# A change to a kernel

A Trainium2 kernel in raw Bass. Each change is traced through the code before it is run; then its result is given, and at the end why.

## The inputs

The reference program's inputs, by name, type and shape:

~~~text
L0_attn_x: float32 [1, 1024, 512]
L0_attn_wq_a: float32 [128, 512]
L0_attn_q_a_ln_w: float32 [128]
L0_attn_wq_b: float32 [4096, 128]
L0_attn_wkv_a: float32 [96, 512]
L0_attn_kv_a_ln_w: float32 [32]
L0_attn_wkv_b: float32 [6144, 32]
L0_attn_wo: float32 [512, 4096]
L0_ffn_gate_w: int32 [1376, 512]
L0_ffn_gate_s: float32 [1]
L0_ffn_up_w: int32 [1376, 512]
L0_ffn_up_s: float32 [1]
L0_ffn_down_w: int32 [512, 1376]
L0_ffn_down_s: float32 [1]
L0_c: float32 [1, 512]
L0_wmod: float32 [512, 3072]
~~~

## The kernel

This version passes the check below. Parts that the changes do not touch are left out, as marked.

~~~python
import concourse.bass as bass
from concourse import mybir
from concourse.alu_op_type import AluOpType as ALU
from contextlib import ExitStack, contextmanager
import math
import numpy as np
F32 = mybir.dt.float32
F32R = mybir.dt.float32r
BF16 = mybir.dt.bfloat16
I32 = mybir.dt.int32
ACT = mybir.ActivationFunctionType
AX = mybir.AxisListType
P = 128
S, D, H = 1024, 512, 32
R, L, HALF = 128, 32, 32
NOPE, VD = 64, 128
I = 1376
G, HG = 8, 4
KR = 2 * HALF + L
KD = D // P
NS = S // P
QB = 512
NQB = S // QB
NC, IT = I // P, I % P
EPS_RMS, EPS_LN = 1e-6, 1e-5
FLOOR = 0.25
MASKED = -1e30
STEPS = [(qb, kt) for qb in range(NQB) for kt in range((qb + 1) * QB // P)]
NSTEP = len(STEPS)
def softmax_scale():
    m = 0.1 * math.log(128.0) + 1.0
    return (NOPE + 2 * HALF) ** -0.5 * m * m
def width(qb, kt):
    return min(QB, (qb + 1) * QB - kt * P)
class Count:
    def __init__(self, handle):
        self.h, self.n = handle, 0
    def inc(self, ins, k=1):
        ins.then_inc(self.h, k)
        self.n += k
        return self.n
def build(nc, t, out):
    pe, act, dve, pool, sp = nc.tensor, nc.scalar, nc.vector, nc.gpsimd, nc.sync
    top = ExitStack()
    with top:
        def sem(name):
            return Count(top.enter_context(nc.semaphore(name)))
        def sb(name, shape, dt=F32, where=top):
            return where.enter_context(nc.sbuf_tensor(name, shape, dt))
        s_seen = [sem("s_seen_pool"), sem("s_seen_sp")]
        def wait(eng, s, value):
            eng.wait_ge(s.h, value)
            if not isinstance(value, int) and eng in (sp, pool):
                eng.sem_inc(s_seen[eng is sp].h, 1)
        PS = top.enter_context(nc.psum_tensor("PS", [P, 8, 512], F32))
        ident = sb("ident", [P, P])
        ones = sb("ones", [P, P])
        gate_a = sb("gate_a", [P, D])
        gate_b = sb("gate_b", [P, D])
        lnq = sb("lnq", [P, 1])
# ... lines 61 to 71 left out
        def barrier():
            nc.all_engine_barrier()
# ... lines 74 to 78 left out
        s_const.inc(pool.affine_select(out=ident[:], in_=ident[:], compare_op=ALU.not_equal, fill=1.0,
                                       base=0, pattern=[[-1, P]], channel_multiplier=1))
        with ExitStack() as shared:
            KH = sb("KH", [P, S], F32R, shared)
            KL = sb("KL", [P, S], F32R, shared)
            V = sb("V", [P, NS, L], F32, shared)
            QNH = sb("QNH", [P, S], F32R, shared)
            QNL = sb("QNL", [P, S], F32R, shared)
            cos = sb("cos", [P, S], F32, shared)
            sin = sb("sin", [P, S], F32, shared)
# ... lines 89 to 104 left out
    PS, ident, mv, stats, rstd, mod_col, eps = (sh[k] for k in ("PS", "ident", "mv", "stats", "rstd", "mod_col", "eps"))
# ... lines 106 to 125 left out
        hf, d = divmod(n, KD)
# ... lines 127 to 130 left out
        cols = slice(hf * 512, hf * 512 + 512)
# ... lines 132 to 142 left out
def phase_inputs(nc, t, c, sb, sem, wait, sh):
    pe, act, dve, pool, sp = nc.tensor, nc.scalar, nc.vector, nc.gpsimd, nc.sync
    g = lambda k: sh[k]
    PS, ident, ones, KH, KL, V, QNH, QNL, cos, sin = map(g, ("PS", "ident", "ones", "KH", "KL", "V", "QNH", "QNL", "cos", "sin"))
    gate_a, gate_b, lnq, lnkv, ffn_s, mod_col, eps = map(g, (
        "gate_a", "gate_b", "lnq", "lnkv", "ffn_s", "mod_col", "eps"))
# ... lines 149 to 152 left out
    WA = sb("WA", [P, KD, R + KR + 2 * HALF], F32, c)
    WAH = sb("WAH", [P, KD, R + KR + 2 * HALF], F32R, c)
    WAL = sb("WAL", [P, KD, R + KR + 2 * HALF], F32R, c)
# ... lines 156 to 159 left out
    KF = sb("KF", [P, S], F32, c)
# ... lines 161 to 185 left out
        last = dve.tensor_scalar(scb[:, k, :], ones[:], cT[:, 1, k:k + 1], None, ALU.mult)
# ... lines 187 to 189 left out
    ORDER = [1, 0, 4, 3, 2, 5]
    wait(pe, s_const, 5)
    wait(pe, s_scb, 1)
    for n, which in enumerate(ORDER):
# ... lines 194 to 198 left out
        if n < 4:
# ... lines 200 to 208 left out
            wait(pe, s_mc, n + 1)
        else:
            for k in range(KD):
                ins = pe.matmul(PS[:, n, :], scb[:, k, :], wm[:, b, k, :], start=(k == 0), stop=(k == KD - 1))
# ... lines 213 to 215 left out
            wait(dve, s_mc, s_mc.n)
            dst = gate_a if n == 4 else gate_b
            s_mc.inc(dve.tensor_scalar(tmp[:, 1, :], tmp[:, 0, :], -1.0, None, ALU.mult))
            wait(dve, s_mc, s_mc.n)
            s_mc.inc(dve.tensor_tensor(tmp[:, 1, :], tmp[:, 0, :], tmp[:, 1, :], ALU.max))
            wait(dve, s_mc, s_mc.n)
            s_mc.inc(dve.tensor_scalar(tmp[:, 1, :], tmp[:, 1, :], FLOOR, None, ALU.max))
            s_mc.inc(dve.tensor_scalar(tmp[:, 0, :], tmp[:, 0, :], 0.0, 2.0, ALU.is_ge, ALU.mult))
            wait(dve, s_mc, s_mc.n)
            s_mc.inc(dve.scalar_tensor_tensor(out=dst[:], in0=tmp[:, 0, :], scalar=-1.0, in1=tmp[:, 1, :],
                                              op0=ALU.add, op1=ALU.mult))
            wait(pe, s_mc, s_mc.n)
            wait(dve, s_mc, s_mc.n)
    s_wah = sem("s_wah")
    wait(act, s_wa, 16)
    s_wah.inc(act.activation(WAH[:], WA[:], ACT.Copy))
    wait(pool, s_wah, 1)
    s_wal = sem("s_wal")
    s_wal.inc(pool.tensor_tensor(WAL[:], WA[:], WAH[:].bitcast(F32), ALU.subtract))
    s_hi, s_lo, s_tr, s_full = normalise_transpose(
        nc, c, sb, sem, wait, "1", x, lambda e, st: wait(e, s_xt[st], 16), lambda e: wait(e, s_mc, 4), hH, hL,
        dict(sh, which=0))
    s_pj, s_sq, s_ss, s_rt, s_inv, s_kv = (sem(n) for n in ("s_pj", "s_sqr", "s_ss", "s_rt", "s_inv", "s_kv"))
# ... lines 239 to 241 left out
    for hf in range(2):
        cols = slice(hf * 512, hf * 512 + 512)
        wait(pe, s_lo, KD * (hf + 1))
        for bank, lo, m in ((hf, 0, R), (2 + hf, R, KR), (4 + hf, R + KR, 2 * HALF)):
            for n, (w, h) in enumerate(((WAH, hH), (WAL, hH), (WAH, hL))):
                for k in range(KD):
                    ins = pe.matmul(PS[0:m, bank, :], w[:, k, lo:lo + m], h[:, k, cols],
                                    start=(n == 0 and k == 0), stop=(n == 2 and k == KD - 1))
            s_pj.inc(ins)
    lat = slice(2 * HALF, KR)
    rot = slice(0, 2 * HALF)
    wait(dve, s_rope, 48)
    for hf in range(2):
        cols = slice(hf * 512, hf * 512 + 512)
        wait(act, s_pj, 3 * hf + 1)
        if hf:
# ... lines 258 to 262 left out
        if hf:
            wait(pe, s_rt, 2)
        s_ss.inc(pe.matmul(PS[:, 6, :], ones[:], tmp[:, 0, :], start=True, stop=True))
        wait(pe, s_sq, 2 * hf + 2)
        s_ss.inc(pe.matmul(PS[lat, 7, :], ones[lat, 0:L], tmp[lat, 1, :], start=True, stop=True))
        wait(act, s_ss, 2 * hf + 1)
        s_rt.inc(act.activation(tmp[:, 0, :], PS[:, 6, :], ACT.Sqrt, scale=1.0 / R, bias=eps[:, 0:1]))
# ... lines 270 to 276 left out
        if hf:
            wait(dve, s_kv, 2)
        s_ev.inc(dve.tensor_tensor(tmp[:, 2, :], PS[:, hf, :], tmp[:, 0, :], ALU.mult))
        wait(dve, s_ev, s_ev.n)
        s_ev.inc(dve.tensor_copy(QNH[:, cols], tmp[:, 2, :]))
        wait(dve, s_ev, s_ev.n)
        s_ev.inc(dve.tensor_tensor(QNL[:, cols], tmp[:, 2, :], QNH[:, cols].bitcast(F32), ALU.subtract))
        s_ev.inc(dve.scalar_tensor_tensor(out=KF[lat, cols], in0=PS[lat, 2 + hf, :], scalar=lnkv[lat, :],
                                          in1=tmp[lat, 1, :], op0=ALU.mult, op1=ALU.mult))
        wait(dve, s_ev, s_ev.n)
        s_ev.inc(dve.tensor_tensor(tmp[rot, 2, :], PS[rot, 2 + hf, :], cos[rot, cols], ALU.mult))
        wait(dve, s_pj, 3 * hf + 3)
        s_ev.inc(dve.tensor_tensor(tmp[rot, 0, :], PS[rot, 4 + hf, :], swap_sin[:, cols], ALU.mult))
        wait(dve, s_ev, s_ev.n)
        s_kv.inc(dve.tensor_tensor(KF[rot, cols], tmp[rot, 2, :], tmp[rot, 0, :], ALU.add))
        wait(dve, s_kv, s_kv.n)
        s_kv.inc(dve.tensor_copy(KH[0:KR, cols], KF[0:KR, cols]))
        wait(dve, s_kv, s_kv.n)
        s_kv.inc(dve.tensor_tensor(KL[0:KR, cols], KF[0:KR, cols], KH[0:KR, cols].bitcast(F32), ALU.subtract))
    s_k1 = sem("s_k1")
    s_k1.inc(dve.memset(KH[KR:KR + 1, :].bitcast(F32), 1.0))
    wait(pe, s_kv, 6)
    wait(pe, s_inv, 4)
    wait(pe, s_rt, 4)
    for kt in range(NS):
        ins = pe.transpose(PS[:, 6, kt * L:(kt + 1) * L], KF[lat, kt * P:(kt + 1) * P], ident[lat, lat])
    s_v = sem("s_v")
    s_v.inc(ins)
    wait(dve, s_v, 1)
    s_k1.inc(dve.tensor_copy(V[:].rearrange("p n l -> p (n l)"), PS[:, 6, 0:NS * L]))
    wait(dve, s_k1, 2)
def phase_attention(nc, t, c, sb, sem, wait, sh):
    pe, act, dve, pool, sp = nc.tensor, nc.scalar, nc.vector, nc.gpsimd, nc.sync
    g = lambda k: sh[k]
    PS, ident, ones, KH, KL, V, QNH, QNL, cos, sin = map(g, ("PS", "ident", "ones", "KH", "KL", "V", "QNH", "QNL", "cos", "sin"))
    lnq, attn = g("lnq"), g("attn")
    Q = sb("Q", [P, 2, 2, HG, S], F32R, c)
    WP = sb("WP", [P, 2 * P], F32, c)
    WN = sb("WN", [NOPE, HG, R], F32, c)
    WK = sb("WK", [NOPE, HG, L], F32, c)
    WF = sb("WF", [P, 3 * P], F32, c)
    WH = sb("WH", [P, 3 * P], F32R, c)
    WL = sb("WL", [P, 3 * P], F32R, c)
    RT = sb("RT", [P, 4, 512], F32, c)
    RE = sb("RE", [P, 2, 512], F32, c)
    TQ = sb("TQ", [P, 2, 3, 2, 512], F32R, c)
    PR = sb("PR", [P, 3, HG, QB], F32, c)
    NMa = sb("NMa", [P, HG, NS], F32, c)
    NMb = sb("NMb", [P, HG, NS // 2], F32, c)
    NM = sb("NM", [HG * NS, P], F32R, c)
    RD = sb("RD", [P, QB], F32, c)
    identb = sb("identb", [P, P], BF16, c)
    maskb = sb("maskb", [P, P], BF16, c)
    s_w = sem("s_w")
    s_wf = sem("s_wf")
    s_wh = sem("s_wh")
    s_wl = sem("s_wl")
    s_af = sem("s_af")
    s_ar = sem("s_ar")
    s_re = sem("s_re")
    s_th = sem("s_th")
    s_tl = sem("s_tl")
    s_q = [sem("s_q0"), sem("s_q1")]
    s_nm = sem("s_nm")
    s_nd = sem("s_nd")
    s_st = sem("s_st")
    s_p = sem("s_p")
    s_pv = sem("s_pv")
    s_o = sem("s_o")
    s_rd = sem("s_rd")
    s_mk = sem("s_mk")
    UNITS = 1 + 6 + 12 * HG + 1
    NPAIR = 2 * NSTEP
    s_mk.inc(pool.memset(identb[:], 0.0))
    s_mk.inc(pool.memset(maskb[:], 0.0))
    wait(pool, s_mk, 2)
    s_mk.inc(pool.affine_select(out=identb[:], in_=identb[:], compare_op=ALU.not_equal, fill=1.0, base=0,
                                pattern=[[-1, P]], channel_multiplier=1))
    s_mk.inc(pool.affine_select(out=maskb[:], in_=maskb[:], compare_op=ALU.is_ge, fill=MASKED, base=0,
                                pattern=[[-1, P]], channel_multiplier=1))
    wait(pe, s_mk, 4)
    dve.sem_inc(s_ar.h, 2)
    dve.sem_inc(s_o.h, 1)
    act.sem_inc(s_p.h, 2)
    pe.sem_inc(s_pv.h, 3)
    def load_weights(grp):
        s_w.inc(sp.dma_start(WP[:], t["wq_pe"][bass.ds(grp, 1)].rearrange("g p n -> (g p) n")), 16)
        s_w.inc(sp.dma_start(WN[:].rearrange("p h r -> p (h r)"),
                             t["wq_nope"][bass.ds(grp, 1)].rearrange("g p n -> (g p) n")), 16)
        s_w.inc(sp.dma_start(WK[:].rearrange("p h r -> p (h r)"),
                             t["wk"][bass.ds(grp, 1)].rearrange("g p n -> (g p) n")), 16)
    def side_units(grp, par):
        first = UNITS * grp
        work = []
        def bank(u):
            return PS[:, 6 + u % 2, :]
        def begin(u):
            wait(pe, s_ar, first + u + 1)
        def weights_pe():
            begin(0)
            wait(pe, s_w, 48 * (grp + 1))
            for h in range(HG):
                ins = pe.matmul(bank(0)[:, h * L:(h + 1) * L], WN[:, h, :], WK[:, h, :], start=True, stop=True)
            s_af.inc(ins)
            wait(dve, s_w, 48 * (grp + 1))
            wait(dve, s_wh, grp)
            wait(dve, s_wl, grp)
            s_wf.inc(dve.tensor_scalar(WF[:, 0:2 * P], WP[:], lnq[:], None, ALU.mult))
            wait(dve, s_af, first + 1)
            ins = dve.tensor_scalar(WF[:, 2 * P:], bank(0)[:, 0:HG * L], lnq[:], None, ALU.mult)
            s_ar.inc(ins)
        def weights_split():
            wait(act, s_wf, grp + 1)
            wait(act, s_ar, 2 + first + 1)
            wait(act, s_af, first)
            s_wh.inc(act.activation(WH[:], WF[:], ACT.Copy))
            wait(pool, s_wh, grp + 1)
            s_wl.inc(pool.tensor_tensor(WL[:], WF[:], WH[:].bitcast(F32), ALU.subtract))
        def project(u, block, hf):
            cols = slice(hf * 512, hf * 512 + 512)
            begin(u)
            wait(pe, s_wl, grp + 1)
            for n, (w, q) in enumerate(((WH, QNH), (WL, QNH), (WH, QNL))):
                ins = pe.matmul(bank(u), w[:, block * P:(block + 1) * P], q[:, cols], start=(n == 0), stop=(n == 2))
            s_af.inc(ins)
        def rotary(hf):
            cols = slice(hf * 512, hf * 512 + 512)
            u = 1 + 3 * hf
            half = 2 * grp + hf
            project(u, 0, hf)
            project(u + 1, 1, hf)
            wait(dve, s_af, first + u + 1)
            wait(dve, s_re, 2 * half)
            dve.tensor_tensor(RT[:, 0, :], bank(u), cos[:, cols], ALU.mult)
            s_ar.inc(dve.tensor_tensor(RT[:, 3, :], bank(u), sin[:, cols], ALU.mult))
            wait(dve, s_af, first + u + 2)
            dve.tensor_tensor(RT[:, 1, :], bank(u + 1), sin[:, cols], ALU.mult)
            ins = dve.tensor_tensor(RT[:, 2, :], bank(u + 1), cos[:, cols], ALU.mult)
            s_ar.inc(ins)
            wait(pool, s_ar, 2 + first + u + 2)
            wait(pool, s_tl, half)
            s_re.inc(pool.tensor_tensor(RE[:, 0, :], RT[:, 0, :], RT[:, 1, :], ALU.subtract))
            s_re.inc(pool.tensor_tensor(RE[:, 1, :], RT[:, 2, :], RT[:, 3, :], ALU.add))
        def split(hf):
            u = 3 + 3 * hf
            half = 2 * grp + hf
            project(u, 2, hf)
            wait(act, s_q[hf], 192 * grp)
            wait(act, s_re, 2 * half + 2)
            s_th.inc(act.activation(TQ[:, hf, 0:2, 0, :], RE[:], ACT.Copy))
            wait(act, s_af, first + u + 1)
            s_th.inc(act.activation(TQ[:, hf, 2, 0, :], bank(u), ACT.Copy))
            wait(dve, s_th, 2 * half + 2)
            s_ar.inc(dve.tensor_tensor(TQ[:, hf, 2, 1, :], bank(u), TQ[:, hf, 2, 0, :].bitcast(F32), ALU.subtract))
            wait(pool, s_th, 2 * half + 1)
            s_tl.inc(pool.tensor_tensor(TQ[:, hf, 0:2, 1, :], RE[:], TQ[:, hf, 0:2, 0, :].bitcast(F32), ALU.subtract))
            wait(sp, s_ar, first + u + 1 + 2)
            wait(sp, s_tl, half + 1)
            for h in range(HG):
                for b in range(3):
                    s_q[hf].inc(sp.dma_start(
                        Q[b * 32:(b + 1) * 32, par, :, h, hf * 512:(hf + 1) * 512].bitcast(F32),
                        TQ[h * 32:(h + 1) * 32, hf, b, :, :].bitcast(F32)), 16)
        order = [(h, qt, 0) for qt in range(NS // 2) for h in range(HG)]
        order += [(h, qt, part) for qt in range(NS // 2, NS) for h in range(HG) for part in range(2)]
        def max_unit(u, h, qt, part):
            begin(u)
            wait(pe, s_q[qt * P // 512], 192 * (grp + 1))
            lo = part * 512
            n = min(512, (qt + 1) * P - lo)
            diagonal = (qt + 1) * P == lo + n
            ins = pe.matmul(bank(u)[:, 0:n], Q[0:KR, par, 0, h, qt * P:(qt + 1) * P], KH[0:KR, lo:lo + n],
                            start=True, stop=not diagonal)
            if diagonal:
                ins = pe.matmul(bank(u)[:, n - P:n], identb[:], maskb[:], start=False, stop=True)
            s_af.inc(ins)
            wait(dve, s_af, first + u + 1)
            dst = NMb[:, h, qt - NS // 2:qt - NS // 2 + 1] if part else NMa[:, h, qt:qt + 1]
            s_ar.inc(dve.tensor_reduce(dst, bank(u)[:, 0:n], axis=AX.X, op=ALU.max, negate=True))
        def rows():
            wait(dve, s_ar, 2 + first + UNITS - 1)
            s_nm.inc(dve.tensor_tensor(NMa[:, :, NS // 2:], NMa[:, :, NS // 2:], NMb[:], ALU.min))
            begin(UNITS - 1)
            wait(pe, s_nm, grp + 1)
            s_af.inc(pe.transpose(bank(UNITS - 1)[0:HG * NS, 0:P], NMa[:].rearrange("p h n -> p (h n)"), ident[:]))
            wait(dve, s_af, first + UNITS)
            wait(dve, s_nd, 16 * grp)
            ins = dve.tensor_copy(NM[:], bank(UNITS - 1)[0:HG * NS, 0:P])
            s_ar.inc(ins)
            wait(sp, s_ar, 2 + first + UNITS)
            s_nd.inc(sp.dma_start(Q[KR:KR + 1, par, 0, :, :].rearrange("p h (n q) -> p (h n) q", q=P).bitcast(F32),
                                  NM[:].bitcast(F32)), 16)
        work = [(0, weights_pe), (1, weights_split), (2, lambda: rotary(0)), (3, lambda: split(0)),
                (3, lambda: rotary(1)), (4, lambda: split(1))]
        for n, (h, qt, part) in enumerate(order):
            step = 4 if n < 3 else 5 + (n - 3) * 5 // (len(order) - 3)
            work.append((step, lambda u=7 + n, h=h, qt=qt, part=part: max_unit(u, h, qt, part)))
        work.append((10, rows))
        return work
    def scores(grp, par, s):
        qb, kt = STEPS[s]
        w = width(qb, kt)
        q0 = (qb + 1) * QB - w
        diagonal = kt * P >= qb * QB
        for p in range(2):
            pair = NPAIR * grp + 2 * s + p
            wait(pe, s_p, pair + 1)
            if s == 0 and p == 0:
                wait(pe, s_nd, 16 * (grp + 1))
            for h in (2 * p, 2 * p + 1):
                dst = PS[:, h, 0:w]
                ks = slice(kt * P, (kt + 1) * P)
                pe.matmul(dst, KH[0:KR + 1, ks], Q[0:KR + 1, par, 0, h, q0:q0 + w], start=True, stop=False)
                pe.matmul(dst, KL[0:KR, ks], Q[0:KR, par, 0, h, q0:q0 + w], start=False, stop=False)
                ins = pe.matmul(dst, KH[0:KR, ks], Q[0:KR, par, 1, h, q0:q0 + w], start=False, stop=not diagonal)
                if diagonal:
                    ins = pe.matmul(PS[:, h, 0:P], maskb[:], identb[:], start=False, stop=True)
            s_st.inc(ins)
            wait(act, s_st, pair + 1)
            wait(act, s_pv, NSTEP * grp + s + 1)
            s_p.inc(act.activation(PR[:, s % 3, 2 * p:2 * p + 2, 0:w], PS[:, 2 * p:2 * p + 2, 0:w], ACT.Exp))
    def values(grp, s):
        qb, kt = STEPS[s]
        w = width(qb, kt)
        wait(pe, s_p, 2 + NPAIR * grp + 2 * s + 2)
        if kt == 0:
            wait(pe, s_o, 1 + 2 * grp + qb)
        last = kt == (qb + 1) * QB // P - 1
        for bank, of in ((4, V[:, kt, :]), (5, ones[:, 0:L])):
            for h in range(HG):
                ins = pe.matmul(PS[h * L:(h + 1) * L, bank, QB - w:QB], of, PR[:, s % 3, h, 0:w],
                                start=(kt == 0), stop=last)
        s_pv.inc(ins)
    def store(grp, qb):
        wait(dve, s_pv, 3 + NSTEP * grp + (4 if qb == 0 else NSTEP))
        s_rd.inc(dve.reciprocal(RD[:], PS[:, 5, :]))
        wait(dve, s_rd, 2 * grp + qb + 1)
        s_o.inc(dve.tensor_tensor(attn[:, bass.ds(grp, 1), qb * QB:(qb + 1) * QB].rearrange("p g q -> p (g q)"),
                                  PS[:, 4, :], RD[:], ALU.mult))
    def window(grp, par, side):
        if side:
            wait(sp, s_wf, grp + 1)
            wait(sp, s_af, UNITS * grp + 1)
            load_weights(grp + 1)
        work = side_units(grp + 1, 1 - par) if side else []
        for s in range(NSTEP):
            scores(grp, par, s)
            if s > 0:
                values(grp, s - 1)
            if s == 4:
                store(grp, 0)
            for step, f in work:
                if step == s:
                    f()
        values(grp, NSTEP - 1)
        store(grp, 1)
    load_weights(0)
    for step, f in side_units(0, 0):
        f()
    with nc.Fori(0, (G - 2) // 2) as i:
        window(2 * i, 0, True)
        window(2 * i + 1, 1, True)
    window(G - 2, 0, True)
    window(G - 1, 1, False)
    for e in (act, pe):
        wait(e, s_o, 1 + 2 * G)
    wait(sp, s_nd, 16 * G)
def phase_project(nc, t, c, sb, sem, wait, sh):
    pe, act, dve, pool, sp = nc.tensor, nc.scalar, nc.vector, nc.gpsimd, nc.sync
    g = lambda k: sh[k]
    PS, attn, gate_a, x1, h2H, h2L = map(g, ("PS", "attn", "gate_a", "x1", "h2H", "h2L"))
    s_xr = sem("s_xr")
    s_xr.inc(act.dma_start(x1[:], t["x"].rearrange("(n p) d -> p n d", p=P)), 16)
    s_x1 = sem("s_x1")
    with ExitStack() as m:
        MH = sb("MH", [P, G, D], F32R, m)
        ML = sb("ML", [P, G, D], F32R, m)
        WO = sb("WO", [P, 2, HG, D], F32, m)
        WV = sb("WV", [P, 2, HG, L], F32, m)
        AH = sb("AH", [P, 2, G, P], F32R, m)
        AL = sb("AL", [P, 2, G, P], F32R, m)
        Y = sb("Y", [P, 2, D], F32, m)
        s_wo = [sem("s_wo0"), sem("s_wo1")]
        s_mm, s_mh, s_ml = sem("s_mm"), sem("s_mh"), sem("s_ml")
        for grp in range(G):
            b = grp % 2
            if grp >= 2:
                wait(sp, s_mm, grp - 1)
            s_wo[b].inc(sp.dma_start(WO[:, b], t["wo"][grp].rearrange("p (h d) -> p h d", h=HG)), 16)
            s_wo[b].inc(sp.dma_start(WV[:, b], t["wv"][grp].rearrange("p (h l) -> p h l", h=HG)), 16)
            wait(pe, s_wo[b], 32 * (grp // 2 + 1))
            for h in range(HG):
                ins = pe.matmul(PS[h * L:(h + 1) * L, grp, :], WV[:, b, h, :], WO[:, b, h, :], start=True, stop=True)
            s_mm.inc(ins)
            wait(act, s_mm, grp + 1)
            s_mh.inc(act.activation(MH[:, grp, :], PS[:, grp, :], ACT.Copy))
            wait(dve, s_mh, grp + 1)
            s_ml.inc(dve.tensor_tensor(ML[:, grp, :], PS[:, grp, :], MH[:, grp, :].bitcast(F32), ALU.subtract))
        s_ah, s_al, s_y, s_yr, s_yg = (sem(n) for n in ("s_ah", "s_al", "s_y", "s_yr", "s_yg"))
        wait(pe, s_ml, G)
        wait(pool, s_xr, 16)
        pe.sem_inc(s_y.h, 2)
        pool.sem_inc(s_yg.h, 2)
        def tile(st, b):
            src = attn[:, :, bass.ds(st * P, P)]
            wait(act, s_y, st + 1)
            s_ah.inc(act.activation(AH[:, b], src, ACT.Copy))
            wait(dve, s_ah, st + 1)
            s_al.inc(dve.tensor_tensor(AL[:, b], src, AH[:, b].bitcast(F32), ALU.subtract))
            wait(pe, s_al, st + 1)
            for n, (a, w) in enumerate(((AH, MH), (AL, MH), (AH, ML))):
                for grp in range(G):
                    ins = pe.matmul(PS[:, b, :], a[:, b, grp, :], w[:, grp, :],
                                    start=(n == 0 and grp == 0), stop=(n == 2 and grp == G - 1))
            s_y.inc(ins)
            wait(dve, s_y, 2 + st + 1)
            wait(dve, s_yg, st + 1)
            s_yr.inc(dve.tensor_tensor(Y[:, b], PS[:, b, :], gate_a[:], ALU.mult))
            wait(pool, s_yr, st + 1)
            dst = x1[:, bass.ds(st, 1), :].rearrange("p n d -> p (n d)")
            s_yg.inc(pool.tensor_tensor(dst, dst, Y[:, b], ALU.add))
        with nc.Fori(0, NS // 2) as i:
            for b in range(2):
                tile(2 * i + b, b)
        for e in (pe, dve, act, sp):
            wait(e, s_yg, 2 + NS)
    nc.all_engine_barrier()
    normalise_transpose(nc, c, sb, sem, wait, "2", x1, lambda e, st: None, lambda e: None, h2H, h2L, dict(sh, which=2))
def phase_ffn(nc, t, c, sb, sem, wait, sh, out):
    pe, act, dve, pool, sp = nc.tensor, nc.scalar, nc.vector, nc.gpsimd, nc.sync
    g = lambda k: sh[k]
    PS, gate_b, x1, h2H, h2L, ffn_s, s_out = map(g, ("PS", "gate_b", "x1", "h2H", "h2L", "ffn_s", "s_out"))
    NCH = NC + 1
    hid = sh["wide"]
    hid_last = sb("hid_last", [P, S], F32, c)
    DH = sb("DH", [P, NCH, D], F32R, c)
    DL = sb("DL", [P, NCH, D], F32R, c)
    with ExitStack() as m:
        WI = sb("WI", [P, 2, 2, KD, P], I32, m)
        WH = sb("FWH", [P, 2, 2, KD, P], F32R, m)
        WL = sb("FWL", [P, 2, 2, KD, P], F32R, m)
        DI = sb("DI", [P, 2, D], I32, m)
        SG = sb("SG", [P, S], F32, m)
        s_w = [sem("s_fw0"), sem("s_fw1")]
        s_h, s_l, s_dl, s_g, s_u, s_sg, s_hid = (sem(n) for n in ("s_fh", "s_fl", "s_fd", "s_fg", "s_fu", "s_sg", "s_hid"))
        for s, n in ((s_l, 2), (s_dl, 2), (s_hid, 2), (s_u, 2)):
            dve.sem_inc(s.h, n)
        def chunk(ch, b, m_=P):
            lo = ch * P
            wait(sp, s_l, ch + 1)
            wait(sp, s_dl, ch + 1)
            turn = (ch - b) // 2 if isinstance(ch, int) else None
            for w, name in ((0, "gate_w"), (1, "up_w")):
                s_w[b].inc(sp.dma_start(WI[:, b, w, :, 0:m_], t[name][:, :, bass.ds(lo, m_)]), 16)
            s_w[b].inc(sp.dma_start(DI[0:m_, b, :], t["down_w"][bass.ds(lo, m_), :]), 16)
            return turn
        def chunk_work(ch, turn, b, m_=P):
            wait(act, s_w[b], 48 * (turn + 1))
            wait(act, s_u, ch + 1)
            s_h.inc(act.activation(WH[:, b, :, :, 0:m_], WI[:, b, :, :, 0:m_], ACT.Copy))
            wait(dve, s_h, 2 * ch + 1)
            s_l.inc(dve.tensor_tensor(WL[:, b, :, :, 0:m_], WI[:, b, :, :, 0:m_], WH[:, b, :, :, 0:m_].bitcast(F32), ALU.subtract))
            dh = DH[0:m_, bass.ds(ch, 1), :].rearrange("p c d -> p (c d)")
            dl = DL[0:m_, bass.ds(ch, 1), :].rearrange("p c d -> p (c d)")
            s_h.inc(act.activation(dh, DI[0:m_, b, :], ACT.Copy))
            wait(dve, s_h, 2 * ch + 2)
            s_dl.inc(dve.tensor_tensor(dl, DI[0:m_, b, :], dh.bitcast(F32), ALU.subtract))
            wait(pe, s_l, 2 + ch + 1)
            wait(pe, s_hid, ch + 1)
            for w, s in ((0, s_g), (1, s_u)):
                for hf in range(2):
                    for n, (a, h) in enumerate(((WH, h2H), (WL, h2H), (WH, h2L))):
                        for k in range(KD):
                            ins = pe.matmul(PS[0:m_, 4 * b + 2 * w + hf, :], a[:, b, w, k, 0:m_],
                                            h[:, k, hf * 512:(hf + 1) * 512],
                                            start=(n == 0 and k == 0), stop=(n == 2 and k == KD - 1))
                s.inc(ins)
            wait(act, s_g, ch + 1)
# ... lines 655 to 675 left out
    HH = sb("HH", [P, 2, NCH, P], F32R, c)
    HL = sb("HL", [P, 2, NCH, P], F32R, c)
    Y = sb("Y2", [P, 2, D], F32, c)
    OT = sb("OT", [P, 2, D], F32, c)
    s_hh, s_hl, s_y, s_yr, s_ot = (sem(n) for n in ("s_hh", "s_hl", "s_y2", "s_yr2", "s_ot"))
    pe.sem_inc(s_y.h, 2)
    s_st = [sem("s_store0"), sem("s_store1")]
# ... lines 683 to 686 left out
    def tile(st, i, b):
        wait(act, s_y, st + 1)
        for m_, ch in ((P, slice(0, NC)), (IT, slice(NC, NC + 1))):
# ... lines 690 to 692 left out
            s_hh.inc(act.activation(dst, src, ACT.Copy))
            wait(dve, s_hh, 2 * st + (1 if m_ == P else 2))
            s_hl.inc(dve.tensor_tensor(dst_lo, src, dst.bitcast(F32), ALU.subtract))
        wait(pe, s_hl, 2 * st + 2)
# ... lines 697 to 705 left out
        s_yr.inc(dve.scalar_tensor_tensor(out=Y[:, b], in0=PS[:, b, :], scalar=ffn_s[:, 2:3], in1=gate_b[:],
                                          op0=ALU.mult, op1=ALU.mult))
        wait(pool, s_yr, 2 + st + 1)
        wait(pool, s_st[b], 16 * (i + 1))
        s_ot.inc(pool.tensor_tensor(OT[:, b], x1[:, bass.ds(st, 1), :].rearrange("p n d -> p (n d)"), Y[:, b], ALU.add))
        wait(sp, s_ot, 2 + st + 1)
# ... lines 712 to 715 left out
    for b in range(2):
        wait(sp, s_st[b], 16 * (NS // 2 + 1))
    nc.all_engine_barrier()
def rotary_tables():
    dim, base, factor, orig = 2 * HALF, 10000.0, 128.0, 1024
    def corr(r):
        return dim * math.log(orig / (r * 2 * math.pi)) / (2 * math.log(base))
    low, high = max(math.floor(corr(32.0)), 0), min(math.ceil(corr(1.0)), dim - 1)
    hi = high + 0.001 if low == high else float(high)
    ramp = np.clip((np.arange(dim // 2, dtype=np.float32) - low) / (hi - low), 0.0, 1.0)
    keep = 1.0 - ramp
    extra = 1.0 / base ** (np.arange(0, dim, 2, dtype=np.float32) / dim)
    inv = extra / factor * (1.0 - keep) + extra * keep
    freqs = np.outer(np.arange(S, dtype=np.float32), inv)
    return np.cos(freqs).astype(np.float32), np.sin(freqs).astype(np.float32)
def kernel(**inputs):
# ... lines 732 to 741 left out
    t = {
# ... lines 743 to 748 left out
        "ffn_s": np.tile(np.concatenate([a["L0_ffn_gate_s"], a["L0_ffn_up_s"], a["L0_ffn_down_s"]]), (P, 1)),
        "cos": np.tile(cosT, (4, 1)),
        "sin": np.tile(sinT, (4, 1)),
# ... lines 752 to 763 left out
    for name, v in t.items():
        v = np.ascontiguousarray(v)
        arrays["in_" + name] = v
        aps[name] = nc.dram_tensor("in_" + name, v.shape, mybir.dt.from_np(v.dtype), kind="ExternalInput").ap()
    out = nc.dram_tensor("out_0", (S, D), F32, kind="ExternalOutput").ap()
# ... lines 769 to 772 left out
~~~

## The check

Each version is built for the chip and then run in the instruction-level simulator with its race detector on. The run must end, and the outputs must be finite and agree with the reference within bounds. A version can fail by a data race, a semaphore race, a deadlock, NaN or inf, wrong values, a read of memory that it has not written, or a refusal by the build. The simulator fills memory that was never written with NaN and refuses most reads of bytes that still belong to an earlier tile.

## Change 1, to the kernel above

~~~diff
--- before.py
+++ after.py
@@ -319,7 +319,7 @@
     WL = sb("WL", [P, 3 * P], F32R, c)
     RT = sb("RT", [P, 4, 512], F32, c)
     RE = sb("RE", [P, 2, 512], F32, c)
-    TQ = sb("TQ", [P, 2, 3, 2, 512], F32R, c)
+    TQ = sb("TQ", [P, 3, 2, S], F32R, c)
     PR = sb("PR", [P, 3, HG, QB], F32, c)
     NMa = sb("NMa", [P, HG, NS], F32, c)
     NMb = sb("NMb", [P, HG, NS // 2], F32, c)
@@ -336,7 +336,7 @@
     s_re = sem("s_re")
     s_th = sem("s_th")
     s_tl = sem("s_tl")
-    s_q = [sem("s_q0"), sem("s_q1")]
+    s_q = [sem(f"s_q{h}") for h in range(HG)]
     s_nm = sem("s_nm")
     s_nd = sem("s_nd")
     s_st = sem("s_st")
@@ -345,7 +345,10 @@
     s_o = sem("s_o")
     s_rd = sem("s_rd")
     s_mk = sem("s_mk")
-    UNITS = 1 + 6 + 12 * HG + 1
+    UQ = 1 + 3 * NQB
+    UM = HG * (NS + NS // 2) + 1
+    UNITS = UQ + UM
+    unit_of = {}
     NPAIR = 2 * NSTEP
     s_mk.inc(pool.memset(identb[:], 0.0))
     s_mk.inc(pool.memset(maskb[:], 0.0))
@@ -357,190 +360,227 @@
     wait(pe, s_mk, 4)
     dve.sem_inc(s_ar.h, 2)
     dve.sem_inc(s_o.h, 1)
+    pool.sem_inc(s_wl.h, 1)
+    pool.sem_inc(s_re.h, 1)
+    pool.sem_inc(s_tl.h, 1)
+    sp.sem_inc(s_nd.h, 16)
+    for h in range(HG):
+        sp.sem_inc(s_q[h].h, 48)
     act.sem_inc(s_p.h, 2)
     pe.sem_inc(s_pv.h, 3)
+    pe.sem_inc(s_st.h, NPAIR)
     def load_weights(grp):
         s_w.inc(sp.dma_start(WP[:], t["wq_pe"][bass.ds(grp, 1)].rearrange("g p n -> (g p) n")), 16)
         s_w.inc(sp.dma_start(WN[:].rearrange("p h r -> p (h r)"),
                              t["wq_nope"][bass.ds(grp, 1)].rearrange("g p n -> (g p) n")), 16)
         s_w.inc(sp.dma_start(WK[:].rearrange("p h r -> p (h r)"),
                              t["wk"][bass.ds(grp, 1)].rearrange("g p n -> (g p) n")), 16)
-    def side_units(grp, par):
-        first = UNITS * grp
-        work = []
-        def bank(u):
-            return PS[:, 6 + u % 2, :]
-        def begin(u):
-            wait(pe, s_ar, first + u + 1)
-        def weights_pe():
-            begin(0)
+    def send_queries(grp, par):
+        wait(sp, s_tl, 1 + 2 * (grp + 1))
+        if not isinstance(grp, int) or grp > 1:
+            wait(sp, s_st, NPAIR + NPAIR * (grp - 1))
+        for h in range(HG):
+            for b in range(3):
+                s_q[h].inc(sp.dma_start(Q[b * 32:(b + 1) * 32, par, :, h, :].bitcast(F32),
+                                        TQ[h * 32:(h + 1) * 32, b, :, :].bitcast(F32)), 16)
+    class Side:
+        def __init__(self, first, parity):
+            self.first, self.parity, self.at = first, parity, 0
+        def take(self):
+            n, u = self.first + self.at, (self.parity + self.at) % 2
+            self.at += 1
+            wait(pe, s_ar, n + 1)
+            return n, PS[:, 6 + u, :]
+    def queries(side, grp):
+        def weights():
+            n, bank = side.take()
+            unit_of["weights"] = side.at
             wait(pe, s_w, 48 * (grp + 1))
             for h in range(HG):
-                ins = pe.matmul(bank(0)[:, h * L:(h + 1) * L], WN[:, h, :], WK[:, h, :], start=True, stop=True)
+                ins = pe.matmul(bank[:, h * L:(h + 1) * L], WN[:, h, :], WK[:, h, :], start=True, stop=True)
             s_af.inc(ins)
             wait(dve, s_w, 48 * (grp + 1))
-            wait(dve, s_wh, grp)
-            wait(dve, s_wl, grp)
+            wait(dve, s_wl, 1 + grp)
             s_wf.inc(dve.tensor_scalar(WF[:, 0:2 * P], WP[:], lnq[:], None, ALU.mult))
-            wait(dve, s_af, first + 1)
-            ins = dve.tensor_scalar(WF[:, 2 * P:], bank(0)[:, 0:HG * L], lnq[:], None, ALU.mult)
-            s_ar.inc(ins)
-        def weights_split():
+            wait(dve, s_af, n + 1)
+            s_ar.inc(dve.tensor_scalar(WF[:, 2 * P:], bank[:, 0:HG * L], lnq[:], None, ALU.mult))
             wait(act, s_wf, grp + 1)
-            wait(act, s_ar, 2 + first + 1)
-            wait(act, s_af, first)
+            wait(act, s_ar, 2 + n + 1)
             s_wh.inc(act.activation(WH[:], WF[:], ACT.Copy))
             wait(pool, s_wh, grp + 1)
             s_wl.inc(pool.tensor_tensor(WL[:], WF[:], WH[:].bitcast(F32), ALU.subtract))
-        def project(u, block, hf):
+        def project(block, hf):
             cols = slice(hf * 512, hf * 512 + 512)
-            begin(u)
-            wait(pe, s_wl, grp + 1)
-            for n, (w, q) in enumerate(((WH, QNH), (WL, QNH), (WH, QNL))):
-                ins = pe.matmul(bank(u), w[:, block * P:(block + 1) * P], q[:, cols], start=(n == 0), stop=(n == 2))
+            n, bank = side.take()
+            wait(pe, s_wl, 1 + grp + 1)
+            for k, (w, q) in enumerate(((WH, QNH), (WL, QNH), (WH, QNL))):
+                ins = pe.matmul(bank, w[:, block * P:(block + 1) * P], q[:, cols], start=(k == 0), stop=(k == 2))
             s_af.inc(ins)
-        def rotary(hf):
+            return n, bank
+        def even(hf):
             cols = slice(hf * 512, hf * 512 + 512)
-            u = 1 + 3 * hf
+            n, bank = project(0, hf)
+            wait(dve, s_af, n + 1)
+            wait(dve, s_re, 2 * (2 * grp + hf) + 1)
+            dve.tensor_tensor(RT[:, 0, :], bank, cos[:, cols], ALU.mult)
+            s_ar.inc(dve.tensor_tensor(RT[:, 3, :], bank, sin[:, cols], ALU.mult))
+        def odd(hf):
+            cols = slice(hf * 512, hf * 512 + 512)
             half = 2 * grp + hf
-            project(u, 0, hf)
-            project(u + 1, 1, hf)
-            wait(dve, s_af, first + u + 1)
-            wait(dve, s_re, 2 * half)
-            dve.tensor_tensor(RT[:, 0, :], bank(u), cos[:, cols], ALU.mult)
-            s_ar.inc(dve.tensor_tensor(RT[:, 3, :], bank(u), sin[:, cols], ALU.mult))
-            wait(dve, s_af, first + u + 2)
-            dve.tensor_tensor(RT[:, 1, :], bank(u + 1), sin[:, cols], ALU.mult)
-            ins = dve.tensor_tensor(RT[:, 2, :], bank(u + 1), cos[:, cols], ALU.mult)
-            s_ar.inc(ins)
-            wait(pool, s_ar, 2 + first + u + 2)
-            wait(pool, s_tl, half)
+            n, bank = project(1, hf)
+            wait(dve, s_af, n + 1)
+            dve.tensor_tensor(RT[:, 1, :], bank, sin[:, cols], ALU.mult)
+            s_ar.inc(dve.tensor_tensor(RT[:, 2, :], bank, cos[:, cols], ALU.mult))
+            wait(pool, s_ar, 2 + n + 1)
+            wait(pool, s_tl, half + 1)
             s_re.inc(pool.tensor_tensor(RE[:, 0, :], RT[:, 0, :], RT[:, 1, :], ALU.subtract))
             s_re.inc(pool.tensor_tensor(RE[:, 1, :], RT[:, 2, :], RT[:, 3, :], ALU.add))
         def split(hf):
-            u = 3 + 3 * hf
+            cols = slice(hf * 512, hf * 512 + 512)
             half = 2 * grp + hf
-            project(u, 2, hf)
-            wait(act, s_q[hf], 192 * grp)
-            wait(act, s_re, 2 * half + 2)
-            s_th.inc(act.activation(TQ[:, hf, 0:2, 0, :], RE[:], ACT.Copy))
-            wait(act, s_af, first + u + 1)
-            s_th.inc(act.activation(TQ[:, hf, 2, 0, :], bank(u), ACT.Copy))
+            n, bank = project(2, hf)
+            if hf == 0:
+                for h in range(HG):
+                    wait(act, s_q[h], 48 * (grp + 1))
+            wait(act, s_re, 1 + 2 * half + 2)
+            s_th.inc(act.activation(TQ[:, 0:2, 0, cols], RE[:], ACT.Copy))
+            wait(act, s_af, n + 1)
+            s_th.inc(act.activation(TQ[:, 2, 0, cols], bank, ACT.Copy))
             wait(dve, s_th, 2 * half + 2)
-            s_ar.inc(dve.tensor_tensor(TQ[:, hf, 2, 1, :], bank(u), TQ[:, hf, 2, 0, :].bitcast(F32), ALU.subtract))
+            s_ar.inc(dve.tensor_tensor(TQ[:, 2, 1, cols], bank, TQ[:, 2, 0, cols].bitcast(F32), ALU.subtract))
             wait(pool, s_th, 2 * half + 1)
-            s_tl.inc(pool.tensor_tensor(TQ[:, hf, 0:2, 1, :], RE[:], TQ[:, hf, 0:2, 0, :].bitcast(F32), ALU.subtract))
-            wait(sp, s_ar, first + u + 1 + 2)
-            wait(sp, s_tl, half + 1)
-            for h in range(HG):
-                for b in range(3):
-                    s_q[hf].inc(sp.dma_start(
-                        Q[b * 32:(b + 1) * 32, par, :, h, hf * 512:(hf + 1) * 512].bitcast(F32),
-                        TQ[h * 32:(h + 1) * 32, hf, b, :, :].bitcast(F32)), 16)
-        order = [(h, qt, 0) for qt in range(NS // 2) for h in range(HG)]
-        order += [(h, qt, part) for qt in range(NS // 2, NS) for h in range(HG) for part in range(2)]
-        def max_unit(u, h, qt, part):
-            begin(u)
-            wait(pe, s_q[qt * P // 512], 192 * (grp + 1))
+            wait(pool, s_ar, 2 + n + 1)
+            s_tl.inc(pool.tensor_tensor(TQ[:, 0:2, 1, cols], RE[:], TQ[:, 0:2, 0, cols].bitcast(F32), ALU.subtract))
+        return [(0.20, weights), (0.30, lambda: even(0)), (0.33, lambda: odd(0)), (0.46, lambda: split(0)),
+                (0.52, lambda: even(1)), (0.55, lambda: odd(1)), (0.70, lambda: split(1))]
+    def maxima(side, grp, par):
+        def part_of(h, qt, part):
+            n, bank = side.take()
+            wait(pe, s_q[h], 48 * (grp + 2))
             lo = part * 512
-            n = min(512, (qt + 1) * P - lo)
-            diagonal = (qt + 1) * P == lo + n
-            ins = pe.matmul(bank(u)[:, 0:n], Q[0:KR, par, 0, h, qt * P:(qt + 1) * P], KH[0:KR, lo:lo + n],
+            w = min(512, (qt + 1) * P - lo)
+            diagonal = (qt + 1) * P == lo + w
+            ins = pe.matmul(bank[:, 0:w], Q[0:KR, par, 0, h, qt * P:(qt + 1) * P], KH[0:KR, lo:lo + w],
                             start=True, stop=not diagonal)
             if diagonal:
-                ins = pe.matmul(bank(u)[:, n - P:n], identb[:], maskb[:], start=False, stop=True)
+                ins = pe.matmul(bank[:, w - P:w], identb[:], maskb[:], start=False, stop=True)
             s_af.inc(ins)
-            wait(dve, s_af, first + u + 1)
+            wait(dve, s_af, n + 1)
             dst = NMb[:, h, qt - NS // 2:qt - NS // 2 + 1] if part else NMa[:, h, qt:qt + 1]
-            s_ar.inc(dve.tensor_reduce(dst, bank(u)[:, 0:n], axis=AX.X, op=ALU.max, negate=True))
+            s_ar.inc(dve.tensor_reduce(dst, bank[:, 0:w], axis=AX.X, op=ALU.max, negate=True))
+        def combine():
+            wait(dve, s_ar, 2 + side.first + side.at)
+            s_nm.inc(dve.tensor_tensor(NMa[:, :, NS // 2:], NMa[:, :, NS // 2:], NMb[:], ALU.min))
         def rows():
-            wait(dve, s_ar, 2 + first + UNITS - 1)
-            s_nm.inc(dve.tensor_tensor(NMa[:, :, NS // 2:], NMa[:, :, NS // 2:], NMb[:], ALU.min))
-            begin(UNITS - 1)
+            n, bank = side.take()
             wait(pe, s_nm, grp + 1)
-            s_af.inc(pe.transpose(bank(UNITS - 1)[0:HG * NS, 0:P], NMa[:].rearrange("p h n -> p (h n)"), ident[:]))
-            wait(dve, s_af, first + UNITS)
-            wait(dve, s_nd, 16 * grp)
-            ins = dve.tensor_copy(NM[:], bank(UNITS - 1)[0:HG * NS, 0:P])
-            s_ar.inc(ins)
-            wait(sp, s_ar, 2 + first + UNITS)
+            s_af.inc(pe.transpose(bank[0:HG * NS, 0:P], NMa[:].rearrange("p h n -> p (h n)"), ident[:]))
+            wait(dve, s_af, n + 1)
+            wait(dve, s_nd, 16 * (grp + 1))
+            s_ar.inc(dve.tensor_copy(NM[:], bank[0:HG * NS, 0:P]))
+            wait(sp, s_ar, 2 + n + 1)
             s_nd.inc(sp.dma_start(Q[KR:KR + 1, par, 0, :, :].rearrange("p h (n q) -> p (h n) q", q=P).bitcast(F32),
                                   NM[:].bitcast(F32)), 16)
-        work = [(0, weights_pe), (1, weights_split), (2, lambda: rotary(0)), (3, lambda: split(0)),
-                (3, lambda: rotary(1)), (4, lambda: split(1))]
-        for n, (h, qt, part) in enumerate(order):
-            step = 4 if n < 3 else 5 + (n - 3) * 5 // (len(order) - 3)
-            work.append((step, lambda u=7 + n, h=h, qt=qt, part=part: max_unit(u, h, qt, part)))
-        work.append((10, rows))
-        return work
-    def scores(grp, par, s):
+        parts = [(h, qt, part) for h in range(HG) for qt in range(NS) for part in range(1 + qt * P // 512)]
+        cost = [120 + min(512, (qt + 1) * P - part * 512) for _, qt, part in parts]
+        begin, end = 0.12, 0.88
+        work = []
+        for k, (h, qt, part) in enumerate(parts):
+            work.append((begin + (end - begin) * sum(cost[:k]) / sum(cost), lambda h=h, qt=qt, part=part: part_of(h, qt, part)))
+        return work + [(end + 0.01, combine), (end + 0.03, rows)]
+    def scores(grp, par, s, p):
         qb, kt = STEPS[s]
         w = width(qb, kt)
         q0 = (qb + 1) * QB - w
         diagonal = kt * P >= qb * QB
-        for p in range(2):
-            pair = NPAIR * grp + 2 * s + p
-            wait(pe, s_p, pair + 1)
-            if s == 0 and p == 0:
-                wait(pe, s_nd, 16 * (grp + 1))
-            for h in (2 * p, 2 * p + 1):
-                dst = PS[:, h, 0:w]
-                ks = slice(kt * P, (kt + 1) * P)
-                pe.matmul(dst, KH[0:KR + 1, ks], Q[0:KR + 1, par, 0, h, q0:q0 + w], start=True, stop=False)
-                pe.matmul(dst, KL[0:KR, ks], Q[0:KR, par, 0, h, q0:q0 + w], start=False, stop=False)
-                ins = pe.matmul(dst, KH[0:KR, ks], Q[0:KR, par, 1, h, q0:q0 + w], start=False, stop=not diagonal)
-                if diagonal:
-                    ins = pe.matmul(PS[:, h, 0:P], maskb[:], identb[:], start=False, stop=True)
-            s_st.inc(ins)
-            wait(act, s_st, pair + 1)
-            wait(act, s_pv, NSTEP * grp + s + 1)
-            s_p.inc(act.activation(PR[:, s % 3, 2 * p:2 * p + 2, 0:w], PS[:, 2 * p:2 * p + 2, 0:w], ACT.Exp))
-    def values(grp, s):
+        pair = NPAIR * grp + 2 * s + p
+        wait(pe, s_p, pair + 1)
+        if s == 0 and p == 0:
+            wait(pe, s_nd, 16 * (grp + 2))
+        ks = slice(kt * P, (kt + 1) * P)
+        for h in (2 * p, 2 * p + 1):
+            dst = PS[:, h, 0:w]
+            pe.matmul(dst, KH[0:KR + 1, ks], Q[0:KR + 1, par, 0, h, q0:q0 + w], start=True, stop=False)
+            pe.matmul(dst, KL[0:KR, ks], Q[0:KR, par, 0, h, q0:q0 + w], start=False, stop=False)
+            ins = pe.matmul(dst, KH[0:KR, ks], Q[0:KR, par, 1, h, q0:q0 + w], start=False, stop=not diagonal)
+            if diagonal:
+                ins = pe.matmul(PS[:, h, 0:P], maskb[:], identb[:], start=False, stop=True)
+        s_st.inc(ins)
+        wait(act, s_st, NPAIR + pair + 1)
+        wait(act, s_pv, NSTEP * grp + s + 1)
+        s_p.inc(act.activation(PR[:, s % 3, 2 * p:2 * p + 2, 0:w], PS[:, 2 * p:2 * p + 2, 0:w], ACT.Exp))
+    def values(grp, s, bank):
         qb, kt = STEPS[s]
         w = width(qb, kt)
-        wait(pe, s_p, 2 + NPAIR * grp + 2 * s + 2)
-        if kt == 0:
-            wait(pe, s_o, 1 + 2 * grp + qb)
-        last = kt == (qb + 1) * QB // P - 1
-        for bank, of in ((4, V[:, kt, :]), (5, ones[:, 0:L])):
-            for h in range(HG):
-                ins = pe.matmul(PS[h * L:(h + 1) * L, bank, QB - w:QB], of, PR[:, s % 3, h, 0:w],
-                                start=(kt == 0), stop=last)
-        s_pv.inc(ins)
+        if bank == 4:
+            wait(pe, s_p, 2 + NPAIR * grp + 2 * s + 2)
+            if kt == 0:
+                wait(pe, s_o, 1 + 2 * grp + qb)
+        for h in range(HG):
+            ins = pe.matmul(PS[h * L:(h + 1) * L, bank, QB - w:QB], V[:, kt, :] if bank == 4 else ones[:, 0:L],
+                            PR[:, s % 3, h, 0:w], start=(kt == 0), stop=(kt == (qb + 1) * QB // P - 1))
+        if bank == 5:
+            s_pv.inc(ins)
     def store(grp, qb):
         wait(dve, s_pv, 3 + NSTEP * grp + (4 if qb == 0 else NSTEP))
         s_rd.inc(dve.reciprocal(RD[:], PS[:, 5, :]))
         wait(dve, s_rd, 2 * grp + qb + 1)
         s_o.inc(dve.tensor_tensor(attn[:, bass.ds(grp, 1), qb * QB:(qb + 1) * QB].rearrange("p g q -> p (g q)"),
                                   PS[:, 4, :], RD[:], ALU.mult))
-    def window(grp, par, side):
-        if side:
-            wait(sp, s_wf, grp + 1)
-            wait(sp, s_af, UNITS * grp + 1)
-            load_weights(grp + 1)
-        work = side_units(grp + 1, 1 - par) if side else []
-        for s in range(NSTEP):
-            scores(grp, par, s)
+    def window(grp, par, with_maxima, with_queries):
+        side = Side(UQ + UNITS * (grp + 1), UQ % 2)
+        work = []
+        if with_queries:
+            wait(sp, s_wf, grp + 2)
+            wait(sp, s_af, UQ + UNITS * grp + unit_of["weights"])
+        if with_maxima:
+            send_queries(grp + 1, 1 - par)
+            work += maxima(side, grp + 1, 1 - par)
+        if with_queries:
+            load_weights(grp + 2)
+            work += queries(side, grp + 2)
+        work.sort(key=lambda x: x[0])
+        total = sum(width(*STEPS[s]) for s in range(NSTEP))
+        done = 0.0
+        for s in range(NSTEP + 1):
+            parts = []
+            if s < NSTEP:
+                parts += [(3 * width(*STEPS[s]) / 8, lambda p=p: scores(grp, par, s, p)) for p in range(2)]
             if s > 0:
-                values(grp, s - 1)
+                parts += [(width(*STEPS[s - 1]) / 8, lambda b=b: values(grp, s - 1, b)) for b in (4, 5)]
+            for cost, f in parts:
+                if s == NSTEP and f is parts[0][1]:
+                    while work:
+                        run(work)
+                f()
+                done += cost / total
+                while work and work[0][0] <= done:
+                    run(work)
             if s == 4:
                 store(grp, 0)
-            for step, f in work:
-                if step == s:
-                    f()
-        values(grp, NSTEP - 1)
         store(grp, 1)
+    def run(work):
+        work.pop(0)[1]()
     load_weights(0)
-    for step, f in side_units(0, 0):
+    first = Side(0, 0)
+    for _, f in queries(first, 0):
         f()
+    send_queries(0, 0)
+    ahead = Side(UQ, UQ % 2)
+    wait(sp, s_wf, 1)
+    load_weights(1)
+    work = maxima(ahead, 0, 0) + queries(ahead, 1)
+    work.sort(key=lambda x: x[0])
+    while work:
+        run(work)
     with nc.Fori(0, (G - 2) // 2) as i:
-        window(2 * i, 0, True)
-        window(2 * i + 1, 1, True)
-    window(G - 2, 0, True)
-    window(G - 1, 1, False)
+        window(2 * i, 0, True, True)
+        window(2 * i + 1, 1, True, True)
+    window(G - 2, 0, True, False)
+    window(G - 1, 1, False, False)
     for e in (act, pe):
         wait(e, s_o, 1 + 2 * G)
-    wait(sp, s_nd, 16 * G)
+    wait(sp, s_nd, 16 * (G + 1))
 def phase_project(nc, t, c, sb, sem, wait, sh):
     pe, act, dve, pool, sp = nc.tensor, nc.scalar, nc.vector, nc.gpsimd, nc.sync
     g = lambda k: sh[k]
~~~

### Trace

1. Hunks in order.
- `TQ` becomes `[P, 3, 2, S]` (block, hi/lo, column).
- `s_q` goes from one semaphore per half to one per head, four in all.
- `UNITS` becomes `UQ + UM`; `unit_of` is new.
- Starting increments are added: `s_wl`, `s_re`, `s_tl` by 1, `s_nd` by 16, each `s_q` by 48, `s_st` by `NPAIR`.
- `send_queries` gathers the Q DMAs. `Side`, `queries` and `maxima` replace `side_units`, on PSUM banks 6 and 7.
- `scores` is cut per pair and `values` per bank. `window` interleaves the pieces by cost and runs maxima of `grp + 1` with queries of `grp + 2`.
- The prologue runs queries 0, then maxima 0 with queries 1. The final wait on `s_nd` changes.

2. Sizes and counts. `TQ` held 2·3·2·512 = 6144 elements per partition and holds 3·2·1024 = 6144. `UQ` = 7, `UM` = 4·12 + 1 = 49, `UNITS` = 56, `NSTEP` = 4 + 8 = 12, `NPAIR` = 24. `parts` gives 4 heads × (4·1 + 4·2) = 48, and `rows` is the 49th.

3. Does every unit raise `s_af` and `s_ar` exactly once? `weights`, `even`, `odd`, `split`, `part_of` and `rows` each do; `combine` takes no unit. Prologue units are 0..6, then `ahead` 7..62. Window 0 starts at 7 + 56 = 63, window 1 at 119, window 6 at 399 with 49 units, window 7 has none. The numbering is contiguous.

4. Banks. `take` waits `s_ar >= n + 1`; with the starting 2, units 0..n-2 are consumed. The bank alternates, `UNITS` is even and `UQ % 2` is 1, so unit n shares its bank with n-2. In `split`, ACT reads the bank first, and DVE's `s_ar` comes after `s_th >= 2 * half + 2`; in `even` and `odd` the second of two DVE reads raises it, and the VectorE queue is FIFO. No bank is refilled early.

5. The wait `wait(act, s_af, first)` before `WH` is gone. Can ACT overwrite `WH` or Pool overwrite `WL` while PE still projects group grp-1? ACT waits `s_ar >= 2 + n + 1` for the weights unit, whose DVE instruction follows `wait(dve, s_af, n + 1)`. The Trainium skill's TensorE page states that matmuls start and complete in program order, so that increment covers the earlier projections. Pool's old read of `WH` is covered by `wait(dve, s_wl, 1 + grp)`, which also frees `WF`. Ordered.

6. `RT` and `RE`. Half 0: `even` wants `s_re >= 1`, the starting value; half 1 wants 3, after both Pool ops of half 0; group 7 half 1 (half 15) wants 31 = 1 + 30. `odd` has Pool wait `s_tl >= half + 1`, so the preceding split has read `RE`; ACT's read is covered since that `s_tl` instruction waited `s_th`. `s_ar` of `odd` also covers the two writes of `even`, earlier on the same queue.

7. `TQ`. For group grp, ACT waits all four `s_q[h] >= 48 * (grp + 1)`: 48 for group 0 (start only), 96 for group 1 (send 0 complete), 384 for group 7. Only `hf == 0` waits, but ACT runs `hf == 1` later and one send covers both halves. DVE's and Pool's low parts follow `s_th`. The new `wait(pool, s_ar, 2 + n + 1)` places DVE's low block before `s_tl`, so `s_tl >= 1 + 2 * (grp + 1)` in `send_queries` means all three blocks, both halves.

8. Three DMAs share one `s_q[h]`; the DMA page warns about shared counts with transfers in flight. The waits ask for the full total: PE wants `48 * (grp + 2)`, 96 for group 0. The next send cannot be issued until `TQ` is rewritten, which needs the previous total, so no later increment fills an earlier count. The start `sp.sem_inc` breaks that page's advice that a DMA semaphore be 0 at first use; its 48 is added before any send, a multiple of 16, and is counted in every threshold. The printed `wait(pool, s_st[b], 16 * (i + 1))` at i = 0 likewise needs a starting 16. `s_nd`: DVE wants `16 * (grp + 1)`, scores `16 * (grp + 2)`, the end 16·9 = 144 = 16 + 8·16.

9. Can a send overwrite `Q` while scores of grp-2 read it? `s_st` starts at 24 and gains 24 per group. `send_queries(2, 0)` waits 24 + 24·1 = 48: all of group 0. `send_queries(1, 1)` in the loop waits 24, already met, and slot 1 is unused. Group 7 waits 168, through group 5. Maxima of grp-2 are earlier on PE. Row `KR`, written by `rows`, follows the transpose's `s_af`, itself after those scores. Scores read the other rows without an `s_q` wait of their own; the maxima waited for every head.

10. `load_weights(grp + 2)`: is `unit_of["weights"]` right on loop trips after the first? It is a build-time number from `ahead`, yet at i = 1 the predecessor is window 3. Both lists are `maxima + queries` with equal keys and the same sort, so the position is the same. Then `UQ + UNITS * grp + at` is the predecessor's weights unit plus one. WP is guarded by `s_wf >= grp + 2`. Before `load_weights(1)`, `WN` and `WK` are covered through the `s_tl` wait of `send_queries(0, 0)`. `s_w` totals are 48 per group, never overlapped.

11. `NMa`, `NMb`. `combine` at 0.89 follows every part, whose keys are below 0.88, and waits `2 + side.first + side.at`, all issued units. PE transposes after `s_nm >= grp + 1`. Next group's first write waits a later `s_af`, so follows the transpose. Part 1 exists only for qt 4..7, indices 0..3. The mask falls on the diagonal: qt 3 gives 512 = 512, qt 4 part 1 gives 640 = 512 + 128.

12. Split scores and values. `scores` wants `s_p >= pair + 1`, freeing pair-2, which has the same two banks. ACT wants `NPAIR + pair + 1`, matching the starting 24. `PR` slot `s % 3` waits for values of s-3 (start 3), and 12 is divisible by 3. Side units now fall between bank 4 and bank 5 matmuls; they touch banks 6 and 7, so the accumulation groups in 4 and 5 are undisturbed. `s_pv` rises after bank 5. `store(grp, 0)` at s = 4 comes after values of step 3, and values of step 4 wait `s_o`.

13. Deadlock? Each wait is met by an instruction emitted earlier: split before the next `even`, sends before maxima, the previous window's splits before a send. Widths sum to 4608, and the drain at `s == NSTEP` empties `work` before the last values. Closures over `s` are called within their own trip. The last loop window, 5, serves queries 7; window 6 serves maxima 7.

14. Parts of `build` and `kernel` are left out; the diff does not touch them. The one new expression form is `grp - 1` on a loop value; nothing printed suggests a refusal.

15. Weighing: no fault found. The riskiest new access is the early send into `Q` of slot `par` while older scores may be running; `wait(sp, s_st, NPAIR + NPAIR * (grp - 1))` closes it. The forecast is a pass, with the remaining doubt on starting increments of DMA semaphores and loop-value arithmetic.

Verdict before the run: it passes the check (chance of passing: 84 in 100).

### Result

The version passed the check.

## Why change 1 passed

A near version deadlocked:

~~~text
DeadlockException: Deadlock detected!
simulate(): machine quiescent with 21 timeline(s) still parked — deadlock:
  core 0 I-621: parked on SemWait { wait: SyncWait { sync_type: semaphore, id: 153, ant_name: Some("s_tl"), wait_mode: sem_ge_imm, wait_value: Some(2), wait_reg: None }, receive_overhead_ns: 35 }
  core 0 I-647: parked on SemWait { wait: SyncWait { sync_type: semaphore, id: 151, ant_name: Some("s_re"), wait_mode: sem_ge_imm, wait_value: Some(5), wait_reg: None }, receive_overhead_ns: 8 }
  core 0 I-651: parked on SemWait { wait: SyncWait { sync_type: semaphore, id: 152, ant_name: Some("s_th"), wait_mode: sem_ge_imm, wait_value: Some(4), wait_reg: None }, receive_overhead_ns: 7 }
[cut]
~~~

From that version to this one:

~~~diff
--- before.py
+++ after.py
@@ -452,6 +452,6 @@
             wait(pool, s_ar, 2 + n + 1)
             s_tl.inc(pool.tensor_tensor(TQ[:, 0:2, 1, cols], RE[:], TQ[:, 0:2, 0, cols].bitcast(F32), ALU.subtract))
-        return [(0.22, weights), (0.34, lambda: even(0)), (0.37, lambda: odd(0)), (0.50, lambda: even(1)),
-                (0.53, lambda: odd(1)), (0.62, lambda: split(0)), (0.74, lambda: split(1))]
+        return [(0.20, weights), (0.30, lambda: even(0)), (0.33, lambda: odd(0)), (0.46, lambda: split(0)),
+                (0.52, lambda: even(1)), (0.55, lambda: odd(1)), (0.70, lambda: split(1))]
     def maxima(side, grp, par):
         def part_of(h, qt, part):
~~~

It could most easily have broken in the order of the list that `queries` returns. `odd(hf)` makes Pool run `wait(pool, s_tl, half + 1)`. The only increments of `s_tl` are the starting `pool.sem_inc(s_tl.h, 1)` and one Pool instruction per `split`. So `odd(1)` of group 0 needs 2: the start plus `split(0)`. Pool's stream is in order, so `split(0)` must be emitted before `odd(1)`. The list here does that, with `split(0)` at 0.46 and `odd(1)` at 0.55.

The near version emitted `odd(1)` before `split(0)`. Pool then waits for an increment that stands behind the wait in its own stream. The message fits: I-621 is parked on `s_tl` >= 2, `odd(1)`'s wait. I-647 wants `s_re` >= 5 (1 + 2·1 + 2) and I-651 wants `s_th` >= 4 (2·1 + 2): these are `split(1)`'s waits on ACT and DVE, starved behind Pool. ACT had already passed `split(0)`, which needs only `s_re` >= 3, supplied by `odd(0)`.

The version before the change also kept `split(0)` between `rotary(0)` and `rotary(1)`. The rule comes from the code, and the message confirms it.

On a chip. No chip run of this version is shown, and a pass in the simulator leaves that open.

The trace in hindsight. The forecast was right. Step 13 decided it, with "split before the next `even`", on the counts of step 6; neither wrote out `s_tl` >= 2 for `odd(1)`, and the wait that needs the order stands in `odd`.

Step 10 is false in "at i = 1 the predecessor is window 3": i = 1 runs windows 2 and 3, so the predecessor of window 2 is window 1. Its conclusion stands, since every predecessor has the same sorted list.

Step 8's starting 16 for the store semaphore is inferred; its lines are left out. The pass settles step 15's doubts, in the simulator only: the starting increments of DMA semaphores and the loop-value arithmetic are accepted.

To carry over. When work pieces are reordered across engines, check for each wait that the increment it counts on is not emitted later in the same engine's stream, using the first trip's real numbers and the starting increments.
